# A change to a kernel

A Trainium2 kernel in raw Bass. Each change is traced through the code before it is run; then its result is given, and at the end why.

## The inputs

From the reference program:

~~~python
kernel_name = 'mk_xattn_ffn_d2_seqx_r4_72fc23'
~~~

The reference program's inputs, by name, type and shape:

~~~text
x: float32 [4, 512, 256]
ctx_1024: float32 [4, 512, 256]
L0_xattn_Wq: float32 [256, 256]
L0_xattn_bq: float32 [256]
L0_xattn_Wk: float32 [256, 256]
L0_xattn_bk: float32 [256]
L0_xattn_Wv: float32 [256, 256]
L0_xattn_bv: float32 [256]
L0_xattn_Wo: float32 [256, 256]
L0_xattn_bo: float32 [256]
L0_ffn_W_up: float32 [1024, 256]
L0_ffn_W_down: float32 [256, 1024]
L0_ffn_W_q: float32 [512, 256]
L0_ffn_keys: float32 [4, 64, 2, 64]
L0_ffn_down_embed: float32 [1024, 256]
L0_ffn_up_embed: float32 [1024, 256]
L1_xattn_Wq: float32 [256, 256]
L1_xattn_Wk: float32 [256, 256]
L1_xattn_Wv: float32 [256, 256]
L1_ffn_ln_gamma: float32 [256]
L1_ffn_ln_beta: float32 [256]
L1_ffn_gate_w: float32 [8, 256]
L1_ffn_w1: float32 [8, 512, 256]
L1_ffn_w2: float32 [8, 256, 512]
~~~

## The kernel

This version passes the check below. Parts that the changes do not touch are left out, as marked.

~~~python
from collections import namedtuple
from contextlib import ExitStack
import numpy as np
import concourse.bass as bass
from concourse import mybir
ALU = mybir.AluOpType
ACT = mybir.ActivationFunctionType
AX = mybir.AxisListType.X
F32 = mybir.dt.float32
F32R = mybir.dt.float32r
F16 = mybir.dt.float16
U32 = mybir.dt.uint32
P = 128
B, T, D = 4, 512, 256
TT, KC = T // P, D // P
H, DH = 16, 16
HG = 4
NG = H // HG
NU = NG * TT
NPAIR = H // 2
SCALE = DH ** -0.5
BIAS, UNITS = 0.1, 10
HALF = 64
BROW = 3 * DH
NB = 2 * TT
MROW = BROW + NB
LEAD = 7
LASTU = B * NU
# ... lines 29 to 46 left out
NTOK = B * T
# ... lines 48 to 52 left out
TAB = {"expert": (0, ME), "upto": (ME, (ME - 1) * ME), "tile": (ME + (ME - 1) * ME, NTILE)}
# ... lines 54 to 57 left out
def shape_constants():
    k = np.arange(T)
    rows = np.zeros((NB + 1, 2, T), np.float32)
    for c in range(TT):
        here = (k // P == c)
        rows[2 * c, 0] = np.where(here, -1, 0)
        rows[2 * c + 1, 0] = np.where(here, k - P * c, 0)
        rows[2 * c, 1] = np.where(here, 0, np.abs(k - P * c))
        rows[2 * c + 1, 1] = np.sign(k // P - c)
    rows[NB, 0] = 1
    i = np.arange(P)
    sel = np.zeros((2 * NK, 2, NX, YK), np.float32)
# ... lines 70 to 74 left out
    e = np.arange(ME)
    tab = np.zeros((P, NTAB), np.float32)
    def put(name, value):
        at, n = TAB[name]
        tab[:, at:at + n] = value
    put("expert", e)
    put("upto", (e[None, :] <= e[:-1, None]).reshape(-1))
    put("tile", np.arange(NTILE))
    put("row", i[:, None])
    put("base", CAP * e)
    put("token", P * np.arange(B * TT)[None, :] + i[:, None])
    return {
        "c_tab": tab, "c_before": (i[:, None] < i[None, :]).astype(np.float16),
        "c_ident": np.eye(P, dtype=np.float32),
        "c_dist": np.abs(i[:, None] - i[None, :]).astype(np.float32),
        "c_rows": rows,
        "c_sel": sel.reshape(2 * NK, -1),
# ... lines 92 to 99 stand in the diff
SPLIT_OUT = (8, 15, 20, 27, 32, 39, 44, 51)
# ... lines 101 to 109 stand in the diff
        steps = {}
        def add(U, kind, b, i):
            nonlocal n
            by = "a" if kind in EMPTIED_BY_ACT else "d"
            count[by] += 1
            job = Job(n, kind, b, i, by, count[by])
            at[L, kind, b, i] = job
            steps.setdefault(U, []).append(job)
            n += 1
        steps["first"] = []
        for kind, i in FIRST if L == 0 else ():
            add("first", kind, 0, i)
        for U in STEPS[L]:
            steps.setdefault(U, [])
# ... lines 124 to 132 stand in the diff
            scores = [("s", V // NU, 4 * (V % NU) + i) for i in range(4)] if V < LASTU else []
            for kind, b, i in scores[:2] + extra + scores[2:]:
                add(U, kind, b, i)
            if U >= 6 and U % 4 == 2 and U - 6 < LASTU:
                add(U, "ot", (U - 6) // NU, (U - 6) % NU // 4)
            if U % 4 == 1 and 0 <= U + 3 < LASTU:
                add(U, "m", (U + 3) // NU, (U + 3) % NU // 4)
        table.append(steps)
    return table, at, n, count
def front_order():
    order = [("xt", 0, 0), ("xt", 1, 0), ("sim", 0, 0), ("sim", 1, 0), ("T", 0, 0)]
    for s in range(NTL + 3):
        if 0 <= s - 3 < NTL:
            order += [("at", s - 3, 0), ("at", s - 3, 1)]
        if s + 2 < NTL:
            order.append(("sim", s + 2, 0))
        if s % 2 and (s + 3) // 2 < NTL // 2:
            order.append(("xt", (s + 3) // 2, 0))
        if s in (13, 14):
            order.append(("k", 0, s - 13))
        if s == 15:
            order += [("v", 0, 0), ("v", 0, 1), ("cx", 0, 0), ("cx", 0, 1), ("q", 0, 0), ("q", 0, 1)]
        if s + 1 < NTL:
            order.append(("T", s + 1, 0))
    return order
def ring_order():
    order = []
    for s in range(NTL + 1):
        if s < NTL:
            order += [("S", s, h) for h in range(RH)]
        if s:
            order.append(("ff", s - 1, 0))
    return order
class Own:
    def __init__(self, eng, sem):
        self.eng, self.sem, self.k = eng, sem, 0
    def __call__(self, ins):
        ins.then_inc(self.sem, 1)
        self.k += 1
    def wait(self):
        self.eng.wait_ge(self.sem, self.k)
def build(nc, a, out):
    ctx = ExitStack()
# ... lines 176 to 182 stand in the diff
        w_first = sb("w_first", [P, 4, KC, D])
        wo = w_first[:, 3]
        wq, wk, wv = [[w_first[:, i], sb(f"w{name}1", [P, KC, D])] for i, name in enumerate("qkv")]
        gw = sb("gw", [P, KC, ME + 1])
        gcol = sb("gcol", [P, 2 * KC])
        gbc = sb("gbc", [P, 2, ME])
        gwb = sb("gwb", [P, KC, ME])
        bqk = sb("bqk", [P, 2, KC])
        bvc = sb("bvc", [P, KC])
        bo_bc = sb("bo_bc", [P, D])
        last_up = sb("last_up", [P, D])
        ident = sb("ident", [P, P])
        ones = sb("ones", [P, P])
        near = sb("near", [P, P])
        before16 = sb("before16", [P, P], F16)
        ones16 = sb("ones16", [P, P], F16)
        tab = sb("tab", [P, NTAB])
        zero = sb("zero", [P, XW])
        x_tok = sb("x_tok", [P, B, TT, D])
        on = sb("on", [P, TT, D])
        oT = sb("oT", [P, T])
# ... lines 204 to 223 left out
        eb = lambda name, shape, dt=F32: early.enter_context(nc.sbuf_tensor(name, shape, dt))
        sq = eb("sq", [P, NPAIR, T], F32R)
        sk = eb("sk", [P, NPAIR, T], F32R)
        pt = eb("pt", [P, 8, T])
        v_aug = eb("v_aug", [P, 2, TT, H, 32])
        hl = eb("hl", [P, 4, 2, T], F32R)
        ctxT = eb("ctxT", [P, 2, KC, T])
        xnT = eb("xnT", [P, KC, T])
# ... lines 232 to 235 left out
        rowc = eb("rowc", [NB + 1, 2, T], F32R)
# ... lines 237 to 242 left out
        xs = eb("xs", [P, 2, KC, T], F32R)
# ... lines 244 to 251 left out
        rowz = sb("rowz", [NB + 1, T])
        pay = sb("pay", [P, 2, TT, XW])
        xnT3 = sb("xnT3", [P, KC, T])
# ... lines 255 to 299 left out
        turned = [hl[:, i] for i in range(2)]
        xst = [buf.rearrange("p (i k t) -> p i k t", i=2, k=KC) for buf in
               [hl[:, 2 + i].rearrange("p i t -> p (i t)") for i in range(2)] + [xs[:, i].rearrange("p k t -> p (k t)") for i in range(2)]]
# ... lines 303 to 309 left out
        ffh = [on[:].rearrange("p t d -> p (t d)"), wff1[:, 1]]
        half_of = lambda buf, i: buf[:, 4 * i:4 * i + 4, :].rearrange("p a t -> p (a t)")
        ff1s = [half_of(sq, i).rearrange("p (k n) -> p k n", k=KC) for i in range(2)]
        downs = [half_of(sk, i).rearrange("p (k n) -> p k n", k=KC) for i in range(2)]
# ... lines 314 to 322 left out
        ps = ctx.enter_context(nc.psum_tensor("ps", [P, 8, 512], F32))
        table, at, jobs, emptied = attention_jobs()
        early_n = range(at[1, "s", 0, 0].n, at[1, "s", 0, 4 * LEAD].n)
        jbank = lambda job: (EARLY if job.n in early_n else JBANK)[job.n % 3]
        inorder = {job.n: job for job in at.values()}
        front = {item: n for n, item in enumerate(front_order())}
        order6 = front_order()
        pairs = {item: n for n, item in enumerate(ring_order())}
        order4 = ring_order()
        pair_of = lambda item: ps[:, 2 + 2 * (pairs[item] % 2):4 + 2 * (pairs[item] % 2), :].rearrange("p a t -> p (a t)")
        s_x = [sem(f"x_in{b}") for b in range(B)]
        s_ctx = [sem(f"ctx_in{i}") for i in range(2)]
        s_wk = sem("key_weights_in"); s_wqk = sem("query_weights_in"); s_w = sem("weights_in"); s_late = sem("late_weights_in"); s_ci = sem("consts_in")
        s_selin = sem("selector_in"); s_sel = sem("selector_ready")
        s_conv = sem("consts_ready"); s_ms = sem("memsets_done"); s_wret_ps = sem("wret_psum")
        s_wret = sem("wret_ready"); s_gi = sem("gate_psum"); s_rowin = sem("const_rows_in"); s_rowc = sem("const_rows_ready")
# ... lines 339 to 345 stand in the diff
        s_n1 = sem("ln1_out"); s_wh = sem("weights_hi"); s_wl = sem("weights_split")
        s_front = sem("front_psum"); s_fe = sem("front_emptied"); s_xsl = sem("x_split")
        s_top = sem("top8_ready"); s_small = sem("top8_exp"); s_rz = sem("top8_sum"); s_cl = sem("clamped_pairs"); s_wc = sem("clamped_weight")
        s_tl = sem("sim_lo")
        s_S = sem("logit_psum"); s_pe = sem("p_exp"); s_pm = sem("p_masked")
        s_hd = sem("hd_psum"); s_u = sem("u_ready"); s_w4 = sem("expert_weights"); s_sum = sem("heads_added"); s_pown = sem("pool_own")
        s_f = sem("ff_psum"); s_fs = sem("ff_silu"); s_pre = sem("first_rows_low"); s_fd = sem("ff_down"); s_yu = sem("y_up"); s_x2 = sem("x2_ready")
        s_cn = sem("first_norm_out"); s_v2 = sem("ln2_seed"); s_r2 = sem("ln2_rstd")
        s_zero = sem("expert_rows_zeroed"); s_tab = sem("tables_in"); s_zr = sem("zero_rows_ready")
        s_raw = [sem(f"raw_weights_in{i}") for i in range(2)]
        s_wsp = sem("expert_weights_split"); s_wxo = [sem(f"expert_weights_out{i}") for i in range(2)]; s_wx = [sem(f"expert_in{e}") for e in range(ME)]
        s_seed = sem("ln3_seed"); s_rs3 = sem("ln3_rstd"); s_ln3 = sem("ln3_out")
        s_gm = sem("gate_shifted"); s_ge = sem("gate_exp"); s_pick = sem("experts_picked")
        s_row = sem("sim_rows_ready"); s_rows = sem("expert_rows_known"); s_sent = [sem(f"rows_sent{i}") for i in range(2)]
        s_tile = sem("tile_tables"); s_xr = [sem(f"tile_in{i}") for i in range(3)]
        s_t1 = sem("tile_turned"); s_xh = sem("tile_hi"); s_xl = sem("tile_split")
        s_up = sem("up_psum"); s_gelu = sem("gelu_ready"); s_t2 = sem("gelu_turned")
        s_gh = sem("gelu_hi"); s_gl = sem("gelu_split"); s_dn = sem("down_psum")
        s_meta = sem("tile_rows_out"); s_y = sem("y_scaled"); s_yo = [sem(f"y_sent{i}") for i in range(3)]
        s_yin = [sem(f"y_in{i}") for i in range(4)]; s_fin = sem("out_ready")
        s_o = sem("out_stored")
        s_own = sem("dve_own")
        NQK, NW, NLATE, NCI, NROW = 2, 8, 9, 3, 4
        kcut = lambda w: w.rearrange("(k p) n -> p k n", p=P)
        tokens = lambda v: v.rearrange("(t p) d -> p t d", p=P)
        block = ctx.enter_context(nc.Block())
        @block.sync
        def _(sp):
            def load_ctx(L, b):
                if L == 0 and b >= 2:
                    sp.wait_ge(s_job, at[0, "v", b - 2, 1].n + 1)
                if L == 1 and b < 2:
                    sp.wait_ge(s_job, at[0, "v", b + 2, 1].n + 1)
                if L == 1 and b == 2:
                    sp.wait_ge(s_front, front["v", 0, 1] + 1)
# ... lines 381 to 407 stand in the diff
                for s in range(2):
                    sp.dma_start(sq[HALF * s + MROW:HALF * s + MROW + 1, 2 * g:2 * g + 2, :].bitcast(F32),
                                 m_sb[8 * s:8 * s + 8, n % 2, :].bitcast(F32)).then_inc(s_mr[n % 2], 16)
            def const_rows(L, s, dst):
                if dst is sk:
                    sp.dma_start(sk[HALF * s + BROW:HALF * s + MROW + 1, :, :].bitcast(F32),
                                 rowc[:, 0, :].bitcast(F32).unsqueeze(1).broadcast_to([NB + 1, NPAIR, T])).then_inc(s_rowin, 16)
                else:
# ... lines 416 to 447 stand in the diff
                    for b in range(B):
# ... lines 449 to 459 stand in the diff
            load_ctx(0, 0)
            for dst, src in ((ident[:], a["c_ident"]), (st_rows, a["c_rows"]), (st_dist, a["c_dist"])):
                sp.dma_start(dst, src).then_inc(s_ci, 16)
            for dst, src in (
                (bo_bc[:], a["bo"].rearrange("(a n) -> a n", a=1).broadcast_to([P, D])), (bvc[:], a["bv"]),
                (st_wq, a["w_ret"].rearrange("(a n) d -> n a d", n=RD)), (st_keys, a["keys"].rearrange("n h p k -> n (h p k)")),
                (gw[:, :, 0:ME], kcut(a["gate"])), (gcol[:, 0:KC], a["gamma"]),
                (gcol[:, KC:2 * KC], a["beta"]), (wo[:], kcut(a["wo0"])),
            ):
                sp.dma_start(dst, src).then_inc(s_w, 16)
            for dst, src in ((tab[:], a["c_tab"]), (before16[:], a["c_before"])):
                sp.dma_start(dst, src).then_inc(s_tab, 16)
            sp.wait_ge(s_rowc, 1)
            for s in range(2):
# ... lines 474 to 480 stand in the diff
            attention(0)
            load_ctx(1, 0)
            load_ctx(1, 1)
            xg_rows = xg.rearrange("(p k) w -> p k w", p=P)
            for i in range(4):
                n = XROWS // P
                k0, k1 = n * i // 4, n * (i + 1) // 4
                sp.dma_start(xg_rows[:, k0:k1, :], zero[:].unsqueeze(1).broadcast_to([P, k1 - k0, XW])).then_inc(s_zero, 16)
            first_rows()
            attention(1)
            sp.wait_ge(s_st, 4 * LASTU)
            sp.wait_ge(s_pv, 2 * LASTU)
            for e in range(4, ME):
                sp.dma_start(wexp[:, (ME - 1 - e) * EW:(ME - e) * EW].bitcast(F32), wx[e]).then_inc(s_wx[e], 16)
            sp.wait_ge(s_tile, 1)
            for i in range(2):
# ... lines 497 to 506 left out
            for b in range(B):
                for i in range(2):
                    sp.dma_start(yfin[:, b, i], tokens(yg[NTOK * i + T * b:NTOK * i + T * (b + 1), :])).then_inc(s_yin[b], 16)
# ... lines 510 to 514 left out
        def _(pool):
            fills = [(eps[:], EPS), (ones[:], 1.0), (v_aug[:], 0.0), (v_aug[:, :, :, :, DH:DH + 1], 1.0),
                     (ones16[:], 1.0), (zero[:], 0.0), (gw[:, :, ME:ME + 1], 1.0 / D)]
            for i, (dst, value) in enumerate(fills):
# ... lines 519 to 521 left out
            def norm(L, b, blocks=range(TT)):
# ... lines 523 to 525 left out
                else:
                    pool.wait_ge(s_job, at[L, "xt", b - 1, 1].n + 1)
# ... lines 528 to 578 left out
            for U in range(LASTU):
# ... lines 580 to 590 left out
                e, part = divmod(U - 5, 6)
                if 0 <= e < ME:
                    if part == 0:
                        split_high(e)
                    if part in (1, 2):
                        split_low(e, part - 1)
# ... lines 597 to 602 left out
            for i, (hi, lo, whole) in enumerate(((downs[0], downs[1], wdown_e), (ff1s[0], ff1s[1], wff1))):
# ... lines 604 to 631 left out
            def add_heads(n):
                for i, h in enumerate((2, 0, 1)):
# ... lines 634 to 679 left out
            for U in STEPS[1]:
                if U >= 6 and U % 4 == 2 and U - 6 < LASTU:
                    b, g = divmod((U - 6) // 4, NG)
                    cols = slice(64 * g, 64 * g + 64)
                    pool.wait_ge(s_jd, at[1, "ot", b, g].done)
                    pool.tensor_tensor(x_tok[:, b, :, cols], x_tok[:, b, :, cols], on[:, :, cols], ALU.add).then_inc(s_res, 1)
                if U == 2:
                    rstd2_newton(2, 4)
                if U in (7, 23):
                    norm(1, 2 + (U - 7) // NU)
                b, part = divmod(U - 21, NU)
                if 0 <= b < B - 1 and part == 0:
                    ln3_newton(b)
                    norm3(b)
                b, part = divmod(U - 33, NU)
                if 0 <= b < B - 1 and part < TT:
                    send_rows(b, (part,))
                if b == B - 1:
                    send_rows(b, range(TT))
                if U in range(11, 27, 2):
                    if U == 11:
                        pool.wait_ge(s_rowin, 16 * NROW * 2)
                    load_expert((U - 11) // 8, (U - 11) // 2 % 4)
# ... lines 703 to 709 stand in the diff
                    pool.wait_ge(s_tile, 1)
                pool.wait_ge(s_meta, j + 1)
                pool.wait_ge(s_y, j + 1)
                pool.indirect_dma_start(yg, bass.IndirectOffsetOnAxis(ap=dest[:, j:j + 1], axis=0), yo[:, j % 3, :], None,
                                        bounds_check=2 * NTOK - 1, oob_is_err=False).then_inc(s_yo[j % 3], 16)
        @block.scalar
        def _(act):
            for dst, src in ((wk[0][:], kcut(a["wk0"])), (bqk[:, 1, :], a["bk"])):
                act.dma_start(dst, src).then_inc(s_wk, 16)
            for dst, src in ((wq[0][:], kcut(a["wq0"])), (bqk[:, 0, :], a["bq"]), (wv[0][:], kcut(a["wv0"]))):
                act.dma_start(dst, src).then_inc(s_wqk, 16)
            def empty(L, job):
                act.wait_ge(s_job, job.n + 1)
                src = ps[:, jbank(job), :]
                if job.kind == "xt":
                    act.copy(xnT[:, job.i, :], src).then_inc(s_ja, 1)
                if job.kind == "on":
                    act.copy(xnT[:, job.i, :], src).then_inc(s_ja, 1)
                if job.kind == "gt":
                    act.copy(xnT3[:, job.i, :], src).then_inc(s_ja, 1)
                if job.kind == "v":
                    if L == 0 and job.b == 0 and job.i == 0:
                        act.wait_ge(s_ms, 4)
                    for h in range(2):
                        ins = act.activation(v_aug[:, job.b % 2, 2 * job.i + h, :, 0:DH],
                                             src[:, h * D:(h + 1) * D].rearrange("p (h c) -> p h c", c=DH), ACT.Relu if L else ACT.Copy)
                    ins.then_inc(s_ja, 1)
# ... lines 737 to 743 stand in the diff
                            act.wait_ge(s_conv, 2)
                        act.activation(dst, src, ACT.Identity, bias=bqk[:, which, job.i:job.i + 1]).then_inc(s_hi, 1)
                    else:
                        act.activation(dst, src, ACT.Relu).then_inc(s_hi, 1)
            def attention(L):
# ... lines 749 to 756 stand in the diff
                    sqrt(1, sd[:, 1:B, :], mv[:, 1:B, :, 1])
                for U in STEPS[L]:
                    Ug = LASTU * L + U
                    if L and U in (-5, -3):
                        weights_copy(NTL - 2 + (U + 5) // 2)
                    if U >= 5 and U % 4 == 1 and U - 5 < LASTU:
                        n = (Ug - 5) // 4
                        act.wait_ge(s_pv, 4 * n + 4)
                        if U > 5:
                            act.wait_ge(s_job, at[L, "ot", (U - 9) // NU, (U - 9) % NU // 4].n + 1)
                        act.copy(oT[:], ps[:, OBANK, :]).then_inc(s_oT, 1)
                    if U == 0:
                        act.wait_ge(s_bo_bc, 1)
                    if L == 1 and U >= 30 and U % NU == 14 and U < 30 + LASTU:
                        act.wait_ge(s_gm, (U - 30) // NU + 1)
                        act.activation(ee[:], lg2[:], ACT.Exp).then_inc(s_ge, 1)
                    for half in range(2):
                        if 0 <= U < LASTU:
                            if half == 0 and U >= 2:
                                act.wait_ge(s_pv, Ug - 1)
                            act.wait_ge(s_st, 2 * Ug + half + 1)
                            act.activation(pt[:, 4 * (U % 2) + 2 * half:4 * (U % 2) + 2 * half + 2, :],
                                           ps[:, 2 + 2 * half:4 + 2 * half, :], ACT.Exp, scale=(BIAS, SCALE)[L]).then_inc(s_e, 1)
                        if half == 0:
# ... lines 781 to 797 stand in the diff
            act.wait_ge(s_ms, 1)
            sqrt(0, sd[:, 0, :], mv[:, 0, :, 1])
            act.wait_ge(s_wk, 16 * 2)
            attention(0)
            def front_copy(dst, item, func=ACT.Copy):
                act.wait_ge(s_front, front[item] + 1)
                act.activation(dst, ps[:, FRONT, :], func).then_inc(s_fe, 1)
            def x_high(p):
                if p >= 4:
                    act.wait_ge(s_f, 2 * (p - 4) + 2)
                    act.wait_ge(s_hd, 2 * (p - 4) + 2)
                front_copy(xst[p % 4][:, 0].rearrange("p k t -> p (k t)"), ("xt", p, 0))
            def sim_copy(n):
                if n >= 2:
                    act.wait_ge(s_front, front["T", n - 2, 0] + 1)
                    act.wait_ge(s_top, n - 1)
                front_copy(simcat[n % 2], ("sim", n, 0))
            def turned_high(n):
                if n >= 2:
                    act.wait_ge(s_S, RH * (n - 1))
                front_copy(turned[n % 2][:, 0], ("T", n, 0))
            def expand(n, h):
# ... lines 820 to 822 left out
                if n >= KEEP[h]:
                    act.wait_ge(*((s_sum, 3 * (n - KEEP[h]) + {2: 1, 0: 2, 1: 3}[h]) if h < 3
                                  else (s_front, front["at", n - KEEP[h], 1] + 1)))
# ... lines 826 to 853 left out
            def weights_copy(n):
                for i in range(2):
                    if n:
                        act.wait_ge(s_yu, n)
                    front_copy(accT[:, 512 * i:512 * i + 512], ("at", n, i))
            def row_high(kind, i):
                front_copy(hl[:, 2 * (kind == "k") + i, 0], (kind, 0, i), ACT.Relu)
            def first_values(i):
                act.wait_ge(s_front, front["v", 0, i] + 1)
                for h in range(2):
                    ins = act.activation(v_aug[:, 0, 2 * i + h, :, 0:DH], ps[:, FRONT, h * D:(h + 1) * D].rearrange("p (h c) -> p h c", c=DH), ACT.Relu)
# ... lines 865 to 939 left out
        def _(pe):
            def bank_free(job):
                if job.n >= 3:
                    last = inorder[job.n - 3]
                    pe.wait_ge({"a": s_ja, "d": s_jd}[last.by], last.done)
            def extra(L, job, part):
                b, i = job.b, job.i
                dst = ps[:, jbank(job), :]
                if part == 0:
                    bank_free(job)
                if job.kind in ("xt", "on", "gt") and part == 0:
                    src = {"xt": xn, "on": on, "gt": pay[:, b % 2]}[job.kind]
                    if job.kind == "on":
                        pe.wait_ge(s_jd, at[L, "ot", b, NG - 1].done)
                    for t in range(TT):
                        if job.kind == "xt" and i == 0:
# ... lines 956 to 960 left out
                if job.kind == "gl" and part == 0:
                    pe.wait_ge(s_ja, at[1, "gt", b, 1].done)
# ... lines 963 to 967 left out
                if job.kind == "rk" and part == 0:
# ... lines 969 to 974 left out
                if job.kind in "kq":
                    w, src = (wk, ctxT[:, b % 2]) if job.kind == "k" else (wq, xnT)
                    if part == 0 and i == 0 and job.kind == "k":
                        pe.wait_ge(s_ctx[b % 2], 16 * (2 * L + b // 2 + 1))
                    if part == 0 and job.kind == "q":
                        pe.wait_ge(s_ja, at[L, "xt", b, 1].done)
                    ins = pe.matmul(dst, w[L][:, part, i * P:(i + 1) * P], src[:, part, :], start=(part == 0), stop=(part == 1))
                    if part:
                        ins.then_inc(s_job, 1)
                if job.kind in ("v", "wo"):
                    w, src = (wv[L], ctxT[:, b % 2]) if job.kind == "v" else (wo, xnT)
                    if job.kind == "wo" and part == 0:
                        pe.wait_ge(s_ja, at[L, "on", b, 1].done)
                    t = 2 * i + part
                    for k in range(KC):
                        ins = pe.matmul(dst[:, part * D:(part + 1) * D], src[:, k, t * P:(t + 1) * P], w[:, k, :], start=(k == 0), stop=(k == KC - 1))
                    if part:
                        ins.then_inc(s_job, 1)
            def score(L, job):
# ... lines 994 to 1000 stand in the diff
            def scores_by_key(L, U, half):
                b, u = divmod(U, NU)
                g, c = divmod(u, TT)
                n = NG * (B * L + b) + g
                if c == 0 and half == 0:
                    pe.wait_ge(s_mr[n % 2], 32 * (n // 2 + 1))
                if U:
                    pe.wait_ge(s_e, 2 * (LASTU * L + U - 1) + half + 1)
                pair = 2 * g + half
                for s in range(2):
                    r = slice(HALF * s, HALF * s + MROW + 1)
                    ins = pe.matmul(ps[:, 2 + 2 * half + s, :], sk[r, pair, c * P:(c + 1) * P], sq[r, pair, :], start=True, stop=True)
                ins.then_inc(s_st, 1)
            def values(L, U):
                b, u = divmod(U, NU)
                g, c = divmod(u, TT)
                Ug = LASTU * L + U
# ... lines 1018 to 1021 left out
                if u == 0 and (b or L == 0):
                    pe.wait_ge(s_ja, at[L, "v", b, 1].done)
# ... lines 1024 to 1031 left out
            def turn_out(L, job):
                bank_free(job)
                pe.wait_ge(s_oT, NG * (B * L + job.b) + job.i + 1)
# ... lines 1035 to 1040 left out
            def turn_max(L, job):
                bank_free(job)
                pe.wait_ge(s_jd, at[L, "s", job.b, 16 * job.i + 15].done)
                n = NG * (B * L + job.b) + job.i
                pe.transpose(ps[0:HG * TT, jbank(job), 0:P], negmax[:, n % 2, :], ident[:]).then_inc(s_job, 1)
            def prologue():
# ... lines 1047 to 1056 left out
                for i, src in enumerate((gw[:, :, 0:ME], gwb[:])):
                    for k in range(KC):
                        ins = pe.matmul(ps[:, 4 + i, 0:ME], ones[:], src[:, k, :], start=(k == 0), stop=(k == KC - 1))
                for k in range(KC):
                    ins = pe.matmul(ps[:, OBANK, 0:D], bv_wide[:, k, :], wo[:, k, :], start=(k == 0), stop=(k == KC - 1))
                ins.then_inc(s_wret_ps, 1)
            def attention(L):
# ... lines 1064 to 1070 left out
                for job in table[L]["first"]:
                    if job.kind == "xt":
# ... lines 1073 to 1077 left out
                    for part in range(2):
                        extra(L, job, part)
# ... lines 1080 to 1082 left out
                for U in STEPS[L]:
                    if L and U in (-5, -3):
                        finish_tile(NTL - 2 + (U + 5) // 2)
                    if L and U == 0:
                        pe.wait_ge(s_x2, NTL // 2)
                        last = inorder[max(n for n in early_n if n % 3 == 2)]
                        pe.wait_ge({"a": s_ja, "d": s_jd}[last.by], last.done)
# ... lines 1090 to 1093 left out
                    extras = [job for job in jobs if job.kind in ("xt", "k", "q", "v", "on", "wo", "gt", "gl", "rk")]
                    keys = 0 <= U < LASTU
# ... lines 1096 to 1103 left out
                    for job in extras:
                        extra(L, job, 0)
                        extra(L, job, 1)
# ... lines 1107 to 1110 left out
                    if 1 <= U <= LASTU:
# ... lines 1112 to 1121 left out
            def front_free(item):
                n = front[item]
                if n:
                    pe.wait_ge(s_fe, n)
                    kind, m, _ = order6[n - 1]
                    if kind == "xt":
                        pe.wait_ge(s_xsl, m + 1)
                    if kind == "T":
                        pe.wait_ge(s_tl, m + 1)
                    if kind in "kq":
                        pe.wait_ge(s_pre, {"k": 1, "q": 3}[kind] + order6[n - 1][2])
# ... lines 1133 to 1138 left out
            def turn_norm(p):
                front_free(("xt", p, 0))
# ... lines 1141 to 1145 left out
            def similarity(n):
                front_free(("sim", n, 0))
                pe.wait_ge(s_xsl, n // 2 + 1)
                tok = slice((n % 2) * P, (n % 2 + 1) * P)
# ... lines 1150 to 1152 left out
            def turn_sim(n):
                front_free(("T", n, 0))
# ... lines 1155 to 1158 left out
            def hidden(n):
# ... lines 1160 to 1163 left out
                tok = slice((n % 2) * P, (n % 2 + 1) * P)
# ... lines 1165 to 1177 left out
            def turn_weights(n, i):
                front_free(("at", n, i))
# ... lines 1180 to 1183 left out
            def add_experts(n, cs):
                for c in cs:
                    if c % 4 == 0:
                        pe.wait_ge(s_fe, front["at", n, c // 4] + 1)
# ... lines 1188 to 1213 left out
            pe.wait_ge(s_jd, at[0, "wo", B - 1, 1].done)
# ... lines 1215 to 1340 left out
        def _(dve):
# ... lines 1342 to 1368 left out
            def empty(L, job):
# ... lines 1370 to 1372 left out
                if job.kind == "s":
                    v, r = divmod(i, 4)
                    n = NG * (B * L + b) + v // 4
                    col = 8 * (r % 2) + 4 * (v // 2 % 2) + 2 * (v % 2) + r // 2
                    dve.tensor_reduce(negmax[:, n % 2, col:col + 1], src, AX, ALU.max, negate=True).then_inc(s_jd, 1)
                if job.kind in ("k", "q"):
                    which = int(job.kind == "k")
                    j = 2 * which + i
                    dve.wait_ge(s_hi, 4 * (B * L + b - L) + {"k": 0, "q": 2}[job.kind] + i + 1)
                    dve.scalar_tensor_tensor(out=hl[:, j, 1], in0=src, scalar=0.0 if L else bqk[:, which, i:i + 1], in1=hl[:, j, 0].bitcast(F32),
                                             op0=ALU.max if L else ALU.add, op1=ALU.subtract).then_inc(s_jd, 1)
                if job.kind == "m":
                    n = NG * (B * L + b) + i
                    if n >= 2:
                        dve.wait_ge(s_mr[n % 2], 32 * (n // 2))
                    dve.tensor_copy(m_sb[:, n % 2, :], src[0:HG * TT, 0:P]).then_inc(s_jd, 1)
                if job.kind == "ot":
                    o4 = src.rearrange("p (t j c) -> p t j c", t=TT, j=HG)
                    if b or i:
                        dve.wait_ge(s_jd, at[L, "ot", (NG * b + i - 1) // NG, (i - 1) % NG].done)
                    own(dve.reciprocal(rec[:], o4[:, :, :, DH]))
                    own.wait()
                    if L == 1 and b:
                        dve.wait_ge(s_res, NG * (b - 1) + i + 1)
                    dve.tensor_tensor(on[:, :, 64 * i:64 * (i + 1)].rearrange("p t (j c) -> p t j c", c=DH), o4[:, :, :, 0:DH],
                                      rec[:].unsqueeze(3).broadcast_to([P, TT, HG, DH]), ALU.mult).then_inc(s_jd, 1)
# ... lines 1399 to 1402 left out
                if job.kind == "wo":
# ... lines 1404 to 1406 left out
                    dve.tensor_tensor(dst, src, dst, ALU.add).then_inc(s_jd, 1)
            def attention(L):
# ... lines 1409 to 1413 left out
                for U in STEPS[L]:
# ... lines 1415 to 1421 left out
                    b, part = divmod(U - 26, NU)
                    if L == 0 and 0 <= b < 3 and part in (0, 1):
                        if part == 0:
                            dve.wait_ge(s_jd, at[0, "wo", b, 1].done)
                        stats(TT * b, x_tok[:, b], range(2 * part, 2 * part + 2))
                        if part:
# ... lines 1428 to 1430 left out
                    b, part = divmod(U - 19, NU)
                    if L == 1 and 0 <= b < B:
                        if part in (0, 1):
                            dve.wait_ge(s_res, NG * (b + 1))
                            stats(0, x_tok[:, b], range(2 * part, 2 * part + 2))
                        if part == 1:
                            ln3_variance(b)
                        if part == 2:
                            ln3_root(b)
                        if part == 9:
                            gate_top(b)
                        if part == 10:
                            gate_index(b)
                        if part == 11:
                            gate_pick(b)
                        if part == 12:
                            gate_weights(b)
                        if part == 13:
# ... lines 1449 to 1475 left out
            def gate_logits(job, src):
# ... lines 1477 to 1479 left out
                dve.tensor_tensor(lg[:], src[:, :, 0:ME], lg2[:], ALU.subtract).then_inc(s_jd, 1)
                dve.wait_ge(s_jd, job.done)
# ... lines 1482 to 1509 left out
            def place_tokens(job, src):
# ... lines 1511 to 1514 left out
                dve.tensor_tensor(base[:], src[:, TT], count, ALU.add).then_inc(s_jd, 1)
# ... lines 1516 to 1520 left out
            def tile_tables():
                per_tile = lambda v, n: v.unsqueeze(1).broadcast_to([P, NTILE, n])
                per_e = lambda v, n: v.unsqueeze(2).broadcast_to([P, NTILE, n])
                dve.wait_ge(s_jd, at[1, "rk", B - 1, 0].done)
# ... lines 1525 to 1588 left out
            def norm1(p):
                if p:
                    dve.wait_ge(s_front, front["xt", p - 1, 0] + 1)
# ... lines 1592 to 1594 left out
            def x_low(p):
                dve.wait_ge(s_fe, front["xt", p, 0] + 1)
                dve.tensor_tensor(xst[p % 4][:, 1].rearrange("p k t -> p (k t)"), ps[:, FRONT, :],
                                  xst[p % 4][:, 0].rearrange("p k t -> p (k t)").bitcast(F32), ALU.subtract).then_inc(s_xsl, 1)
            def turned_low(n):
                dve.wait_ge(s_fe, front["T", n, 0] + 1)
                dve.tensor_tensor(turned[n % 2][:, 1], ps[:, FRONT, :], turned[n % 2][:, 0].bitcast(F32), ALU.subtract).then_inc(s_tl, 1)
            def top8(n):
# ... lines 1603 to 1623 left out
                both = sxy[:, r].rearrange("p h s j -> p (h s) j")
                own(dve.tensor_tensor(ex[:, r, 0:2 * RH, :], both, both[:, :, 0:1].broadcast_to([P, 2 * RH, 8]), ALU.subtract))
# ... lines 1626 to 1636 left out
                dve.scalar_tensor_tensor(out=w, in0=pair_of(("S", n, h)), scalar=thr[:, n % RING, h:h + 1], in1=w, op0=ALU.is_ge, op1=ALU.mult).then_inc(s_pm, 1)
# ... lines 1638 to 1677 left out
            dve.wait_ge(s_jd, at[0, "wo", B - 1, 1].done)
# ... lines 1679 to 1685 left out
            def row_low(kind, i):
                dve.wait_ge(s_fe, front[kind, 0, i] + 1)
                j = 2 * (kind == "k") + i
                dve.scalar_tensor_tensor(out=hl[:, j, 1], in0=ps[:, FRONT, :], scalar=0.0, in1=hl[:, j, 0].bitcast(F32),
                                         op0=ALU.max, op1=ALU.subtract).then_inc(s_pre, 1)
            def first_cx(i):
                dve.wait_ge(s_front, front[("cx", 0, 0) if i else ("xt", NTL // 2 - 1, 0)] + 1)
# ... lines 1693 to 1741 left out
                own(dve.scalar_tensor_tensor(out=dest[:, j:j + 1], in0=second[:, j:j + 1], scalar=x[:, D + ME:D + ME + 1], in1=skip[:, j:j + 1],
                                             op0=ALU.add, op1=ALU.add))
                own_wait(dve.tensor_reduce(wsel[:, j:j + 1], mix[:], AX, ALU.add))
                dve.sem_inc(s_meta, 1)
            tile_low(0)
            for j in range(NTILE):
                dve.wait_ge(s_xr[j % 3], 16 * (j // 3 + 1))
                tile_dest(j)
                if j + 1 < NTILE:
                    tile_low(j + 1)
                gelu_low(j)
            for b in range(B):
                dve.wait_ge(s_yin[b], 32)
                own_wait(dve.tensor_tensor(x_tok[:, b], x_tok[:, b], yfin[:, b, 0], ALU.add))
                dve.tensor_tensor(x_tok[:, b], x_tok[:, b], yfin[:, b, 1], ALU.add).then_inc(s_fin, 1)
def layout(i):
    c = np.ascontiguousarray
# ... lines 1759 to 1765 stand in the diff
        "bq": cols(f("L0_xattn_bq")[order]), "bk": cols(f("L0_xattn_bk")[order]), "bv": cols(f("L0_xattn_bv")), "bo": c(f("L0_xattn_bo")),
        "w_ret": c(f("L0_ffn_W_q")), "keys": c(f("L0_ffn_keys").transpose(3, 0, 2, 1)),
        "down_e": c(f("L0_ffn_down_embed")[expert].T), "up_e": c(f("L0_ffn_up_embed")[expert]),
        "ff1": c(f("L0_ffn_W_up").T), "ff2": c(f("L0_ffn_W_down").T),
        "wq1": c(f("L1_xattn_Wq").T[:, order]), "wk1": c(f("L1_xattn_Wk").T[:, order]), "wv1": c(f("L1_xattn_Wv").T),
        "gate": c(f("L1_ffn_gate_w").T), "gamma": cols(f("L1_ffn_ln_gamma")), "beta": cols(f("L1_ffn_ln_beta")),
        "w1": c(f("L1_ffn_w1").transpose(0, 2, 1)), "w2": c(f("L1_ffn_w2").transpose(0, 2, 1)),
    }
def kernel(**inputs):
    import concourse.bacc as bacc
    from concourse.bass_utils import run_bass_kernel_spmd
    nc = bacc.Bacc("TRN2", target_bir_lowering=False, num_devices=1, dynamic_dma_scratch_size=8192)
    arrays = {**layout(inputs), **shape_constants()}
    aps = {k: nc.dram_tensor("in_" + k, v.shape, mybir.dt.from_np(v.dtype), kind="ExternalInput").ap() for k, v in arrays.items()}
    out = nc.dram_tensor("out", (B, T, D), F32, kind="ExternalOutput").ap()
    build(nc, aps, out)
    r = run_bass_kernel_spmd(nc, [{"in_" + k: v for k, v in arrays.items()}], core_ids=[0])
    return r.results[0]["out"]
~~~

## The check

Each version is built for the chip and then run in the instruction-level simulator with its race detector on. The run must end, and the outputs must be finite and agree with the reference within bounds. A version can fail by a data race, a semaphore race, a deadlock, NaN or inf, wrong values, a read of memory that it has not written, or a refusal by the build. The simulator fills memory that was never written with NaN and refuses most reads of bytes that still belong to an earlier tile.

## Change 1, to the kernel above

~~~diff
--- before.py
+++ after.py
@@ -92,8 +92,8 @@
     }
 Job = namedtuple("Job", "n kind b i by done")
 EMPTIED_BY_ACT = ("xt", "v", "on", "gt")
-PREPARE = {-22: ("xt", 0), -21: ("xt", 1), -20: ("k", 0), -17: ("k", 1), -16: ("q", 0), -15: ("q", 1), -13: ("v", 0), -12: ("v", 1)}
-PREPARE_SECOND = {-17: ("xt", 0), -16: ("xt", 1), -15: ("k", 0), -14: ("k", 1), -13: ("q", 0), -12: ("q", 1), -11: ("v", 0), -10: ("v", 1)}
+PREPARE = {-17: ("xt", 0), -16: ("xt", 1), -14: ("k", 0), -13: ("k", 1), -12: ("q", 0), -11: ("q", 1), -10: ("v", 0), -9: ("v", 1)}
+STACKS = {-10: 0, -8: 1, -4: 2, 0: 3}
 FINISH = {21: ("on", 0), 22: ("on", 1), 23: ("wo", 0), 24: ("wo", 1)}
 ROUTE = {25: ("gt", 0), 26: ("gt", 1), 27: ("gl", 0), 31: ("rk", 0)}
 FIRST = (("k", 0), ("k", 1), ("xt", 0), ("xt", 1), ("q", 0), ("q", 1), ("v", 0), ("v", 1))
@@ -101,9 +101,7 @@
 LOAD_RAW = (10, 16, 22, 28, 34, 40)
 BUSY = {LASTU + 5: 7, LASTU + 13: 2}
 STEPS = (range(-LEAD, LASTU + 9), range(-LEAD, LASTU + 18))
-prepared = lambda b: PREPARE_SECOND if b == 1 else PREPARE
-STACKS = (None, 10, 12, 12)
-NEXT_CTX = (-LEAD, -9)
+NEXT_CTX = (-LEAD, -8)
 def attention_jobs():
     n, count, table, at = 0, {"a": 0, "d": 0}, [], {}
     for L in range(2):
@@ -124,9 +122,8 @@
             V = U + LEAD
             extra = []
             for b in range(B):
-                prepare = prepared(b)
-                if b and U - NU * b in prepare:
-                    extra.append((prepare[U - NU * b][0], b, prepare[U - NU * b][1]))
+                if b and U - NU * b in PREPARE:
+                    extra.append((PREPARE[U - NU * b][0], b, PREPARE[U - NU * b][1]))
                 late = (FINISH, ROUTE)[L]
                 if U - NU * b in late:
                     extra.append((late[U - NU * b][0], b, late[U - NU * b][1]))
@@ -176,7 +173,6 @@
     with ctx:
         sb = lambda name, shape, dt=F32: ctx.enter_context(nc.sbuf_tensor(name, shape, dt))
         sem = lambda name: ctx.enter_context(nc.semaphore(name))
-        rows = nc.dram_tensor("qk_rows", (2, B, 4, 3, P, T), F32, kind="Internal").ap()
         xg = nc.dram_tensor("expert_rows", (XROWS, XW), F32, kind="Internal").ap()
         yg = nc.dram_tensor("expert_out", (2 * NTOK, D), F32, kind="Internal").ap()
         wx = nc.dram_tensor("expert_weights_split", (ME, P, EW), F32, kind="Internal").ap()
@@ -339,7 +335,7 @@
         s_bo = sem("bo_psum"); s_bo_bc = sem("bo_ready"); s_va0 = sem("v_pads_ready")
         s_lnv = sem("ln_var"); s_lnd = sem("ln_sd"); s_rstd = sem("ln_rstd"); s_ln = sem("ln_out"); s_ln0 = sem("ln_out_first"); s_ln3l = sem("ln3_out_last")
         s_job = sem("job_psum"); s_jd = sem("job_emptied_dve"); s_ja = sem("job_emptied_act")
-        s_hi = sem("qk_high"); s_dw = sem("rows_written"); s_ld = [sem(f"stack_in{g}") for g in range(NG)]
+        s_hi = sem("qk_high"); s_ld = [sem(f"stack_in{g}") for g in range(NG)]
         s_mr = [sem(f"max_rows_in{i}") for i in range(2)]
         s_st = sem("scoresT_psum"); s_e = sem("probs_ready")
         s_pv = sem("pv_psum"); s_near = sem("near_bias_applied"); s_nr = sem("near_bias_ready"); s_oT = sem("o_copied"); s_xb = sem("x_plus_bo"); s_res = sem("residual_added")
@@ -381,27 +377,21 @@
                 if L == 1 and b == 3:
                     sp.wait_ge(s_job, at[1, "v", 1, 1].n + 1)
                 sp.dma_start(ctxT[:, b % 2], kcut(a["ctx"][b])).then_inc(s_ctx[b % 2], 16)
-            def write_rows(L, b, kind, s):
-                j = 2 * (kind == "k") + s
-                if L and b == 0:
-                    sp.wait_ge(s_pre, {"k": 1, "q": 3}[kind] + s)
-                else:
-                    sp.wait_ge(s_jd, at[L, kind, b, s].done)
-                dst = rows[L, b, j].rearrange("l p t -> p l t")
-                alone, both = (0, slice(1, 3)) if kind == "k" else (2, slice(0, 2))
-                sp.dma_start(dst[:, both, :], hl[:, j].bitcast(F32)).then_inc(s_dw, 16)
-                sp.dma_start(dst[:, alone, :], hl[:, j, 0].bitcast(F32)).then_inc(s_dw, 16)
+            def stack(g, s, dst):
+                for i, part in enumerate((0, 1, 0) if dst is sq else (0, 0, 1)):
+                    at_row = HALF * s + DH * i
+                    sp.dma_start(dst[at_row:at_row + DH, 2 * g:2 * g + 2, :].bitcast(F32),
+                                 hl[2 * DH * g:2 * DH * (g + 1), s if dst is sq else 2 + s, part].bitcast(F32)).then_inc(s_ld[g], 16)
             def load_stacks(L, b, g):
-                if b:
-                    sp.wait_ge(s_st, 2 * (LASTU * L + NU * (b - 1) + 4 * g + 3) + 2)
-                if g == 0:
-                    sp.wait_ge(s_dw, 128 * (B * L + b + 1))
+                sp.wait_ge(s_st, 2 * (LASTU * L + NU * (b - 1) + 4 * g + 3) + 2)
                 for s in range(2):
-                    stack(L, b, g, s, sq)
-                    stack(L, b, g, s, sk)
-            def stack(L, b, g, s, dst):
-                src = rows[L, b, s if dst is sq else 2 + s].rearrange("l (i e) t -> (l i) e t", e=NPAIR)
-                sp.dma_start(dst[HALF * s:HALF * s + BROW, 2 * g:2 * g + 2, :].bitcast(F32), src[:, 2 * g:2 * g + 2, :]).then_inc(s_ld[g], 16)
+                    if g == 0:
+                        sp.wait_ge(s_jd, at[L, "k", b, s].done)
+                    stack(g, s, sk)
+                for s in range(2):
+                    if g == 0:
+                        sp.wait_ge(s_jd, at[L, "q", b, s].done)
+                    stack(g, s, sq)
             def load_max(L, b, g):
                 n = NG * (B * L + b) + g
                 sp.wait_ge(s_jd, at[L, "m", b, g].done)
@@ -416,32 +406,26 @@
                     sp.dma_start(sq[HALF * s + BROW:HALF * s + MROW, :, :].bitcast(F32),
                                  (rowz if L else rowc[:, 1])[0:NB, :].bitcast(F32).unsqueeze(1).broadcast_to([NB, NPAIR, T])).then_inc(s_rowin, 16)
             def first_rows():
-                for s in range(2):
-                    write_rows(1, 0, "k", s)
-                sp.wait_ge(s_dw, 128 * B + 64)
                 sp.wait_ge(s_hd, NTL)
                 for s in range(2):
                     const_rows(1, s, sk)
-                for g in range(NG):
-                    for s in range(2):
-                        stack(1, 0, g, s, sk)
                 for s in range(2):
-                    write_rows(1, 0, "q", s)
+                    sp.wait_ge(s_pre, 1 + s)
+                    for g in range(NG):
+                        stack(g, s, sk)
                 sp.wait_ge(s_f, NTL)
                 sp.wait_ge(s_zr, 1)
                 for s in range(2):
                     const_rows(1, s, sq)
-                sp.wait_ge(s_dw, 128 * (B + 1))
-                for g in range(NG):
-                    for s in range(2):
-                        stack(1, 0, g, s, sq)
+                for s in range(2):
+                    sp.wait_ge(s_pre, 3 + s)
+                    for g in range(NG):
+                        stack(g, s, sq)
             def attention(L):
                 if L == 0:
                     for g in range(NG):
-                        if g == 0:
-                            sp.wait_ge(s_dw, 128)
-                        stack(0, 0, g, 0, sq)
-                        stack(0, 0, g, 0, sk)
+                        for s in range(2):
+                            stack(g, s, sk)
                     sp.wait_ge(s_wret_ps, KC + 1)
                     sp.dma_start(st_sel, a["c_sel"]).then_inc(s_selin, 16)
                 for U in STEPS[L]:
@@ -449,11 +433,8 @@
                         u = U - NU * b
                         if u + 2 in (0, 4, 8, 12):
                             load_max(L, b, (u + 2) // 4)
-                        prepare = prepared(b)
-                        if b and u - 1 in prepare and prepare[u - 1][0] in "kq":
-                            write_rows(L, b, *prepare[u - 1])
-                        if b and u + STACKS[b] in (0, 4, 8, 12):
-                            load_stacks(L, b, (u + STACKS[b]) // 4)
+                        if b and u in STACKS:
+                            load_stacks(L, b, STACKS[u])
                         if b + 2 < B and u == NEXT_CTX[b]:
                             load_ctx(L, b + 2)
             sp.dma_start(x_tok[:, 0], tokens(a["x"][0])).then_inc(s_x[0], 16)
@@ -474,7 +455,7 @@
                 const_rows(0, s, sk)
                 const_rows(0, s, sq)
             for s in range(2):
-                write_rows(0, 0, "k", s)
+                sp.wait_ge(s_jd, at[0, "k", 0, s].done)
             for b in range(1, B):
                 sp.dma_start(x_tok[:, b], tokens(a["x"][b])).then_inc(s_x[b], 16)
             load_ctx(0, 1)
@@ -703,7 +684,7 @@
                 if U in range(41, 57, 2):
                     if U == 41:
                         pool.wait_ge(s_job, at[1, "v", B - 1, 1].n + 1)
-                        pool.wait_ge(s_dw, 128 * 2 * B)
+                        pool.wait_ge(s_ld[NG - 1], 192 * 2 * B)
                     load_expert(2 + (U - 41) // 8, (U - 41) // 2 % 4)
             for j in range(NTILE):
                 if j == 0:
@@ -737,7 +718,7 @@
                 if job.kind in "kq":
                     which = int(job.kind == "k")
                     if L or job.b:
-                        act.wait_ge(s_dw, 128 * (B * L + job.b))
+                        act.wait_ge(s_ld[NG - 1], 192 * (B * L + job.b))
                     dst = hl[:, 2 * which + job.i, 0]
                     if L == 0:
                         if job.kind == "q" and job.b == 0:
@@ -749,8 +730,6 @@
                 for job in table[L]["first"]:
                     empty(L, job)
                 if L == 0:
-                    for s in range(2):
-                        first_query_rows(s)
                     for g in range(NG):
                         first_stacks(g)
                     act.activation(near[:], st_dist, ACT.Exp, scale=-BIAS).then_inc(s_nr, 1)
@@ -781,17 +760,13 @@
                             for job in table[L][U]:
                                 if job.kind in ("xt", "k", "q", "v", "on", "gt"):
                                     empty(L, job)
-            def first_query_rows(s):
-                act.wait_ge(s_jd, at[0, "q", 0, s].done)
-                dst = rows[0, 0, s].rearrange("l p t -> p l t")
-                act.dma_start(dst[:, 0:2, :], hl[:, s].bitcast(F32)).then_inc(s_dw, 16)
-                act.dma_start(dst[:, 2, :], hl[:, s, 0].bitcast(F32)).then_inc(s_dw, 16)
             def first_stacks(g):
-                if g == 0:
-                    act.wait_ge(s_dw, 128)
-                for i, dst in ((1, sq), (3, sk)):
-                    src = rows[0, 0, i].rearrange("l (i e) t -> (l i) e t", e=NPAIR)
-                    act.dma_start(dst[HALF:HALF + BROW, 2 * g:2 * g + 2, :].bitcast(F32), src[:, 2 * g:2 * g + 2, :]).then_inc(s_ld[g], 16)
+                for s in range(2):
+                    if g == 0:
+                        act.wait_ge(s_jd, at[0, "q", 0, s].done)
+                    for i, part in enumerate((0, 1, 0)):
+                        at_row = HALF * s + DH * i
+                        act.dma_start(sq[at_row:at_row + DH, 2 * g:2 * g + 2, :].bitcast(F32), hl[2 * DH * g:2 * DH * (g + 1), s, part].bitcast(F32)).then_inc(s_ld[g], 16)
             def sqrt(i, dst, src):
                 act.wait_ge(s_lnv, i + 1)
                 act.activation(dst, src, ACT.Sqrt, bias=eps[:]).then_inc(s_lnd, 1)
@@ -994,7 +969,7 @@
                 v, i = divmod(job.i, 4)
                 pair, t, s = v // 2, 2 * (v % 2) + i // 2, i % 2
                 if v % 4 == 0 and i == 0:
-                    pe.wait_ge(s_ld[v // 4], 64 * (B * L + job.b + 1))
+                    pe.wait_ge(s_ld[v // 4], 192 * (B * L + job.b + 1))
                 bank_free(job)
                 r = slice(HALF * s, HALF * s + MROW)
                 pe.matmul(ps[:, jbank(job), :], sq[r, pair, t * P:(t + 1) * P], sk[r, pair, :], start=True, stop=True).then_inc(s_job, 1)
@@ -1759,7 +1734,7 @@
     f = lambda n: np.asarray(i[n])
     cols = lambda v: c(v.reshape(KC, P).T)
     expert = np.arange(NE).reshape(NX, 2, YK).transpose(1, 0, 2).reshape(-1)
-    order = np.array([(2 * e + s) * DH + ch for s in range(2) for ch in range(DH) for e in range(NPAIR)])
+    order = np.array([(2 * e + s) * DH + ch for s in range(2) for g in range(NG) for ch in range(DH) for e in (2 * g, 2 * g + 1)])
     return {
         "x": c(f("x")), "ctx": c(f("ctx_1024").transpose(0, 2, 1)),
         "wq0": c(f("L0_xattn_Wq").T[:, order]), "wk0": c(f("L0_xattn_Wk").T[:, order]), "wv0": c(f("L0_xattn_Wv").T), "wo0": c(f("L0_xattn_Wo").T),
~~~

### Trace

1. The diff in order.
- `PREPARE` becomes one table (xt at -17 and -16, k at -14 and -13, q at -12 and -11, v at -10 and -9). `PREPARE_SECOND` and `prepared` go. `STACKS` becomes {-10:0, -8:1, -4:2, 0:3}. `NEXT_CTX` is now (-7, -8).
- `attention_jobs` uses `PREPARE` for every b.
- The DRAM tensor `rows` and the semaphore `s_dw` go.
- `write_rows` goes. `stack(g, s, dst)` now copies `hl` to `sq`/`sk` in three DMAs, on `s_ld[g]`.
- `load_stacks`, `first_rows`, the start of `attention(0)` and the SP loop use it. SP also waits for k before loading x.
- Pool, Act and PE waits move to `s_ld` with multiples of 192.
- On Act, `first_query_rows` goes and `first_stacks` copies `sq` alone.
- The column `order` in `layout` changes.

2. Row mapping. The new order is s, then g, then ch, then e in (2g, 2g+1). In a block of 128, head pair e, channel ch is at partition 32g + 2ch + (e - 2g). The source `hl[2 * DH * g:2 * DH * (g + 1), ...]` is 32 x 512 elements. The destination is [16, 2, 512], also 16384 elements, and source row 2ch + e' meets (ch, e'). For g=0 that is rows 0..31 and for g=3 rows 96..127. `order` has 2*4*16*2 = 256 entries, and wq, wk, bq and bk all use it. The passing m_sb copy also pairs unequal shapes ([8,128] into [1,2,512]). The partition step stays in dim 0 on both sides, so the mapping holds.

3. Parts. Old k layers: `alone` = 0 is high and slice(1,3) is high, low, giving high, high, low. New k is (0, 0, 1). Old q layers were high, low, high, and new q is (0, 1, 0). They are equal.

4. Counts on `s_ld[g]`. Each batch has two s, two destinations and three parts: 12 DMAs, or 192. For L=0, b=0, SP issues six for sk and Act six for sq. For L=1, b=0, `first_rows` issues 6 + 6. Both match PE's `192 * (B * L + job.b + 1)`: 192 first, 960 at L=1 b=0, 1536 last. Pool's 192*2*B = 1536 matches too. Could the next batch's increments meet an earlier wait? `load_stacks` first waits on `s_st` of the previous batch. PE issued that step after its own `s_ld[g]` wait, so they cannot.

5. Does Act's single wait on `s_ld[NG - 1]` protect `hl` against the DMAs of groups 0 to 2? The Trainium skill's page on DMA says completion is not FIFO per issuing engine. Job k of b+1 is at U = 16(b+1)-14 = 16b+2, where V = 16b+9. PE passed the `s_ld[2]` wait at V = 16b+8, and those for 0 and 1 before. Act's `s_job` wait on k then covers groups 0, 1 and 2, and the explicit wait covers group 3. The hl reuse is ordered.

6. Can the stack schedule block? For b, group 0 is loaded at U=16b-10. It needs `s_st` of step 16b-13 and q,1 emptied (job at 16b-11). Scores want it at 16b-7. Group 3 is loaded at 16b, needs step 16b-1, and is wanted at V=16b+12, so U=16b+5. Act's wait on group 3 comes at 16b+2. No cycle appears. Context: v of b=1 is at U=7, and ctx 3 loads at 8 after `at[..., "v", 1, 1]`.

7. First rows of layer 1. sk stacks follow `s_hd` NTL and `s_pre` 1+s. sq stacks follow `s_f` NTL, `s_zr` and `s_pre` 3+s. DVE's `row_low` increments `s_pre` after the high half, so both parts are present. At the start of layer 0, sk stacks no longer wait for q. Whether some staging buffer lies in sk is decided in omitted lines.

8. The moved `xt` and `q` jobs share `xnT` with `on` and `wo`. Writers on Act: `if job.kind == "xt": act.copy(xnT[:, job.i, :], src)` and `if job.kind == "on": act.copy(xnT[:, job.i, :], src)`. Readers on PE: q and wo. In the old layer 0 with b=2: xt at U=10, 11; q at 16, 17; on(0) at 21, 22; wo(0) at 23, 24. For b=3, xt is at 26, after wo. So each use was separate in time.

9. New, b=2: xt at 15, 16; k at 18, 19; q,0 at 20; q,1 at U = 32-11 = 21. `FINISH` has 21: ("on", 0) for b=0, so on(0),0 is at U=21 too. For b=3, q,1 is at 37 beside on(1),0 at 37. Is q,1 issued before on? In `attention_jobs` the loop `for b in range(B)` appends b=0 first, so `extra` = [("on",0,0), ("q",2,1)] and jobs are s, s, on, q, s, s.

10. PE runs `for job in extras:` in that order: on's transposes, its `s_job` increment, then q,1. q,1 reads `src[:, part, :]` with src = xnT for part 0 and part 1. Its waits are `bank_free`, which looks at job n-3 (the first s of this step, emptied by DVE), and `s_ja` >= `at[L, "xt", b, 1].done`, which xt(2),1 met at U=16. Neither holds Act back nor depends on on's copy.

11. Act on its side: `act.wait_ge(s_job, job.n + 1)` for on, then the copy into `xnT[:, 0, :]`. This needs only on's transposes, not q,1's matmul, which is a later job. Act empties jobs in table order, so on comes before q there too. The printed on branch has no wait for q,1. A wait for q,1 there could not come through the earlier jobs.

12. So part 0 of q(2),1 reads `xnT[:, 0]` on PE while Act writes it with attention output, and nothing orders them. If the copy lands first, q for batch 2 takes half its contraction from batch 0's attention output: wrong values besides. The engines are independent and only semaphores order them. Layer 1 is free of this, since its late jobs are in `ROUTE` and write `xnT3`.

13. Other neighbours: v_aug for b is written at 16b-10, after values of b-2 ended near 16b-15. xt for b=3 at 31 follows wo(0),1 at 24. Neither adds a fault.

14. Weighing: the copies, counts, order and hl reuse hold. The merged `PREPARE` pushes q,1 of b+2 behind on,0 of b in the same step, with unordered write and read of `xnT[:, 0]`. The race detector should report this in layer 0 at U=21, before any output comparison. Wrong values would be the second symptom.

Verdict before the run: it fails with a data race (chance of passing: 4 in 100).

### Result

The version failed with a data race.

~~~text
RaceCondition: Single-core race (core 0)
WRITE(xnT) without proper synchronization with prior op READ(xnT) which is PE instruction #397, but this WRITE is only synchronized with PE instructions through #396.
Prior Instruction I-5232 :  PE Matmult wait:S[job_emptied_act]>=10 out=[dt.float32@ps_set+3584:[[4096, 128], [1, 512]]] in=[dt.float32@xnT_set:[[1024, 128], [1, 512]], dt.float32@w_first_set+128:[[2048, 128], [1, 128]]] start_tensor_calc=True stop_tensor_calc=False tile_size=(128, 128) tile_position=(0, 0) 
Current Instruction I-2665 : ACT TensorCopy wait:S[job_psum]>=146 out=[dt.float32@xnT_set:[[1024, 128], [1, 512]]] in=[dt.float32@ps_set+512:[[4096, 128], [1, 512]]]  update:S[job_emptied_act]++1
~~~

## Trying a fix

Steps 9 to 12 found it: prior PE #397 is part 0 of `("q", 2, 1)`, and Act's on copy waits for `job_psum` 146, covering PE only through #396. Adding later batches first puts q before on, so that same wait covers both parts of q.

~~~diff
--- before.py
+++ after.py
@@ -122,5 +122,5 @@
             V = U + LEAD
             extra = []
-            for b in range(B):
+            for b in reversed(range(B)):
                 if b and U - NU * b in PREPARE:
                     extra.append((PREPARE[U - NU * b][0], b, PREPARE[U - NU * b][1]))
~~~

The on job now follows q on PE, so its `s_job` count covers both q matmuls, at U=21 and U=37. Job numbers, banks and emptying counts are rebuilt from the same table. The order also changes beside v, and for rk against xt in layer 1; no printed wait needs the old order. The remaining risk is an assumption in left-out engine code or a second fault in the new stack schedule. Chance of passing: 80 in 100.

The patched version passed the check.

The run confirms that no race is left in the simulator once `q` precedes `on`; the patched version was not run on a chip. The patch cures the fault and keeps `PREPARE` whole. It gives up the early issue of `on` and `wo` beside the later batch's `q` and `v`, and in layer 1 needlessly puts `xt` before `rk`. Adding the `FINISH` jobs in a loop after the `PREPARE` jobs would give layer 0 the same order and mend the fault too (not run).

## Why change 1 failed

A write to a buffer must be ordered after every read that needs the old contents and before every read that needs the new ones. By the Trainium skill's TensorE page, matmuls complete in program order, so a wait on a job covers the matmuls issued before it and none issued after it. Before the change, `q` 1 of batch 2 sat at U=17, four steps ahead of `on`. A chip could be harmed too: engines synchronise only through semaphores, and an early copy gives `q` attention output (not run).

The trace in hindsight. The forecast of a data race was right. Steps 9 to 12 decided it. Step 9's "jobs are s, s, on, q, s, s" leaves out `m`, which is also added at U=21 after the scores; the order of `on` and `q` stands. Step 12's "its late jobs are in `ROUTE` and write `xnT3`" is too wide: `gt` does, `gl` and `rk` do not, though none writes `xnT`. Step 7 left staging in sk open; the patched version's pass settles it, for the simulator.

To carry over. When a schedule table moves jobs that share one buffer, list every reader and writer by step for each batch, and for each read and write on different engines find the wait that orders them. Where two fall in one step, also check the order in which they are issued: a wait on the earlier job does not cover a read issued after it.
